# Start-up path of the two-layer LoRA kernel: the first W1 block loaded, transposed and split in halves, with the B0 preparation semaphores merged

A Trainium2 kernel in raw Bass, reviewed for correctness before it was run.

## The reference

~~~python
import numpy as np
import jax
import jax.numpy as jnp
def _softmax(x, axis=-1):
    return jax.nn.softmax(x, axis=axis)
def _gelu(x):
    return jax.nn.gelu(x, approximate=True)
def _silu(x):
    return jax.nn.silu(x)
def _sigmoid(x):
    return jax.nn.sigmoid(x)
def _layernorm(x, axis=-1, eps=1e-05):
    m = jnp.mean(x, axis=axis, keepdims=True)
    v = jnp.var(x, axis=axis, keepdims=True)
    return (x - m) / jnp.sqrt(v + eps)
def _scatter_add(tgt, idx, src, axis=0):
    return tgt.at[idx].add(src)
def _segment_sum(src, seg, n):
    return jax.ops.segment_sum(src, seg, n)
kernel_name = 'mk_cond_resid_d2_seqx_r4_ffe75e'
def setup_inputs(seed: int=0):
    np.random.seed(seed)
    _w = jnp.asarray
    def _rec_inputs():
        import jax
        import jax.numpy as jnp
        _rk = jax.random.key(seed)
        x = -0.000125 + 0.9999 * jax.random.normal(jax.random.fold_in(_rk, 1), (8, 256, 1024), jnp.float32)
        _lenS = 256 - jax.random.randint(jax.random.fold_in(_rk, 7), (8,), 0, max(1, 256 // 4) + 1, jnp.int32)
        _lenS2 = 256 - jax.random.randint(jax.random.fold_in(_rk, 8), (8,), 0, max(1, 256 // 4) + 1, jnp.int32)
        itok_B_0_2 = jax.random.randint(jax.random.fold_in(_rk, 11), (8,), 0, 3, jnp.int32)
        itok_B_0_23 = jax.random.randint(jax.random.fold_in(_rk, 12), (8,), 0, 24, jnp.int32)
        return (x, itok_B_0_2, itok_B_0_23)
    x, itok_B_0_2, itok_B_0_23 = _rec_inputs()
    def _L0_cond_setup():
        import jax, jax.numpy as jnp
        import numpy as np
        B, S, D_IN, D_OUT = (4, 512, 1024, 1024)
        R, NUM_LABELERS = (32, 5)
        LORA_SCALING = 16 / 32
        key = jax.random.key(seed)
        k1, k2, k3, k4, k5 = jax.random.split(key, 5)
        x = jax.random.normal(k1, (B, S, D_IN), dtype=jnp.float32)
        labeler_index = jax.random.randint(k2, (B,), 0, NUM_LABELERS, dtype=jnp.int64)
        W = jax.random.normal(k3, (D_OUT, D_IN), dtype=jnp.float32) * 0.02
        lora_A = jax.random.normal(k4, (NUM_LABELERS, D_IN, R), dtype=jnp.float32) * 0.02
        lora_B_w = jax.random.normal(k5, (D_OUT, R), dtype=jnp.float32) * 0.02
        return {'x': x, 'labeler_index': labeler_index, 'W': W, 'lora_A': lora_A, 'lora_B_w': lora_B_w}
    _L0_cond_all = _L0_cond_setup()
    _L0_cond_in = {k: v for k, v in _L0_cond_all.items() if k in ('W', 'lora_A', 'lora_B_w')}
    del _L0_cond_all
    def _L1_cond_setup():
        import jax, jax.numpy as jnp
        import numpy as np
        R = 16
        ALPHA = 32
        SCALING = ALPHA / R
        SLOTS = 32
        IN_F = 1024
        OUT_F = 1024
        B, T = (8, 256)
        key = jax.random.key(seed)
        k1, k2, k3, k4, k5, k6 = jax.random.split(key, 6)
        x = jax.random.normal(k1, (B, T, IN_F), dtype=jnp.float32)
        adapter_mapping = jax.random.randint(k2, (B,), 0, SLOTS, dtype=jnp.int32)
        W = jax.random.normal(k3, (OUT_F, IN_F), dtype=jnp.float32) * 0.02
        b = jax.random.normal(k4, (OUT_F,), dtype=jnp.float32) * 0.02
        lora_As = jax.random.normal(k5, (SLOTS, IN_F, R), dtype=jnp.float32) * 0.02
        lora_Bs = jax.random.normal(k6, (SLOTS, R, OUT_F), dtype=jnp.float32) * 0.02
        return {'x': x, 'adapter_mapping': adapter_mapping, 'W': W, 'b': b, 'lora_As': lora_As, 'lora_Bs': lora_Bs}
    _L1_cond_all = _L1_cond_setup()
    _L1_cond_in = {k: v for k, v in _L1_cond_all.items() if k in ('W', 'b', 'lora_As', 'lora_Bs')}
    del _L1_cond_all
    return {'x': x, 'itok_B_0_2': itok_B_0_2, 'itok_B_0_23': itok_B_0_23, 'L0_cond_W': _L0_cond_in['W'], 'L0_cond_lora_A': _L0_cond_in['lora_A'], 'L0_cond_lora_B_w': _L0_cond_in['lora_B_w'], 'L1_cond_W': _L1_cond_in['W'], 'L1_cond_b': _L1_cond_in['b'], 'L1_cond_lora_As': _L1_cond_in['lora_As'], 'L1_cond_lora_Bs': _L1_cond_in['lora_Bs']}
def reference(x, itok_B_0_2, itok_B_0_23, L0_cond_W, L0_cond_lora_A, L0_cond_lora_B_w, L1_cond_W, L1_cond_b, L1_cond_lora_As, L1_cond_lora_Bs):
    import jax
    import jax.numpy as jnp
    def _L0_cond_ref(x, labeler_index, W, lora_A, lora_B_w):
        import jax, jax.numpy as jnp
        import numpy as np
        B, S, D_IN, D_OUT = (4, 512, 1024, 1024)
        R, NUM_LABELERS = (32, 5)
        LORA_SCALING = 16 / 32
        base = jnp.einsum('bsi,oi->bso', x, W)
        labelers_A = lora_A[labeler_index]
        low = jnp.einsum('bsi,bir->bsr', x, labelers_A)
        delta = jnp.einsum('bsr,or->bso', low, lora_B_w) * LORA_SCALING
        return base + delta
    def _L1_cond_ref(x, adapter_mapping, W, b, lora_As, lora_Bs):
        import jax, jax.numpy as jnp
        import numpy as np
        R = 16
        ALPHA = 32
        SCALING = ALPHA / R
        SLOTS = 32
        IN_F = 1024
        OUT_F = 1024
        B, T = (8, 256)
        base_out = jnp.einsum('bti,oi->bto', x, W) + b
        A = lora_As[adapter_mapping]
        Bm = lora_Bs[adapter_mapping]
        lora_h = jnp.einsum('bti,bir->btr', x, A)
        lora_out = jnp.einsum('btr,bro->bto', lora_h, Bm)
        return base_out + lora_out * SCALING
    x = x + _L0_cond_ref(x, itok_B_0_2, L0_cond_W, L0_cond_lora_A, L0_cond_lora_B_w)
    x = x + _L1_cond_ref(x, itok_B_0_23, L1_cond_W, L1_cond_b, L1_cond_lora_As, L1_cond_lora_Bs)
    return x
_drawn_inputs = setup_inputs
def setup_inputs(seed=0):
    import zlib
    import numpy as np
    out = dict(_drawn_inputs(seed))
    spreads = {}
    factors = {'L1_cond_b': 5.047}
    for name, (base, spread) in spreads.items():
        noise = np.random.default_rng([zlib.crc32(name.encode()), seed]).standard_normal(out[name].shape)
        drawn = base * np.exp(spread * noise) if base else spread * noise
        out[name] = jnp.asarray(drawn.astype(out[name].dtype))
    for name, factor in factors.items():
        out[name] = (out[name] * factor).astype(out[name].dtype)
    return out
~~~

## The kernel before

This version passed the check below.

Parts that the change does not touch are left out, as marked.

~~~python
from contextlib import ExitStack
import concourse.bass as bass
from concourse import mybir
F32 = mybir.dt.float32
F32R = mybir.dt.float32r
BF16 = mybir.dt.bfloat16
I32 = mybir.dt.int32
ALU = mybir.AluOpType
COPY = mybir.ActivationFunctionType.Copy
P = 128
LORA0_SCALE = 16 / 32
LORA1_SCALE = 32 / 16
def two_layer_lora_kernel(nc, x, label0, slot1, w0, a0, b0w, w1, bias, a1, b1, out):
    B, S, D = x.shape
    NL, _, R0 = a0.shape
    NS, _, R1 = a1.shape
    KT = D // P
    CH = S
    G1 = B * R1
    H = D // 2
    HK = KT // 2
    GR = P // 32
    assert (S, D, R0, R1, B) == (256, 1024, 32, 16, 8)
    base = (nc.sbuf_base + 31) // 32 * 32
    SLOT = HK * H * 4
    EYE = 23 * SLOT
    INDEX = EYE + P * 4
    B0A1 = INDEX + 256
    U = B0A1 + 1280
    P_HI = U + 3 * S * 4
    P_LO = P_HI + D * 4
# ... lines 32 to 34 left out
    CT = B0_RAW + 12 * R0 * 4
    C = CT + 3 * H * 4
# ... lines 37 to 70 left out
    vt4, vt4_lo, vt4_hi = big("vt4", 22, F32), big("vt4_lo", 22), big("vt4_hi", 7)
    raw = at("raw", [P, KT * CH], F32, 5 * SLOT)
    xt = at("xt", [P, 4, HK, P], F32, 10 * SLOT)
    lhs = at("lhs", [P, 16, KT, CH], F32R, 6 * SLOT)
    lhs_lo, lhs_hi = lhs[:, 0, :, :], lhs[:, 15, :, :]
    s_sum = at("s_sum", [P, 4, HK, P], F32, 8 * SLOT)
# ... lines 77 to 85 left out
    b0a1_parts = at("b0a1_parts", [P, G1], F32R, 4 * SLOT)
    b0a1_all = at("b0a1_all", [R0, G1], F32, B0A1 + P * 4)
    b0_st = at("b0_st", [P, 12, P], F32R, B0_ST)
    b0_raw = at("b0_raw", [P, 12, R0], F32, B0_RAW)
    a1_raw = at("a1_raw", [P, KT, B, R1], F32, CT)
    a1_st = at("a1_st", [P, KT, 2, G1], F32R, C)
    a1_hi, a1_lo = a1_st[:, :, 0, :], a1_st[:, :, 1, :]
    a1d_hi = at("a1d_hi", [P, HK, G1], F32R, B1_RAW)
    a1d = at("a1d", [P, HK, G1], F32, B1_RAW + HK * G1 * 4)
    a1d_lo = at("a1d_lo", [P, HK, G1], F32R, B1_RAW + HK * G1 * 4)
    ct = at("ct", [G1, D], F32, CT)
    q_part = at("q_part", [R0, H], F32, CT + D * 4)
    q = at("q", [R0, H], F32, U + S * 4)
    c_hi = at("c_hi", [P, KT, G1], F32R, C)
    c_lo = at("c_lo", [P, KT, G1], F32R, C + KT * G1 * 4)
    ac = at("ac", [P, KT, P], F32R, B0_ST)
    a0_raw = at("a0_raw", [P, KT, R0], F32, B0_RAW)
    u_st = at("u_st", [P, S], F32R, U)
    u_sum = at("u_sum", [64, S], F32, U + S * 4)
# ... lines 105 to 107 left out
    e_p = at("e_p", [P, H], F32R, P_LO + H * 4)
    e_hi = at("e_hi", [P, H], F32R, B0_ST + KT * P * 4)
    bias_mask = at("bias_mask", [P, 1], F32, B0A1 + 1024)
    low_mask = at("low_mask", [P, 1], F32, B0A1 + 1056)
    u_part = at("u_part", [64, S], F32, U + 2 * S * 4)
    p_hi = at("p_hi", [P, D], F32R, P_HI)
    b1_raw = at("b1_raw", [P, D], F32, B1_RAW)
    m1_sum = at("m1_sum", [P, H], F32, CT)
    u2_sum = at("u2_sum", [P, H], F32, CT + H * 4)
    z_sum = at("z_sum", [P, H], F32, CT + 2 * H * 4)
    with ExitStack() as ctx:
        bank = [ctx.enter_context(nc.psum_tensor(f"bank{n}", [P, 512], F32)) for n in range(8)]
        def sem(name):
            return ctx.enter_context(nc.semaphore(name))
        index_in = sem("index_in")
        n11_in = [sem(f"n11_in{j}") for j in range(HK)]
        n21_in = [sem(f"n21_in{j}") for j in range(HK)]
        n22_in = [sem(f"n22_in{j}") for j in range(2)]
        n12_in = [sem(f"n12_in{j}") for j in range(2)]
        a11_in = [sem(f"a11_in{j}") for j in range(HK)]
        a12_in = [sem(f"a12_in{j}") for j in range(HK)]
        a22_in = [sem(f"a22_in{j}") for j in range(2)]
        a21_in = [sem(f"a21_in{j}") for j in range(2)]
        b0_in, a1_in, bias_in = sem("b0_in"), sem("a1_in"), sem("bias_in")
        x_in, a0_in, b1_in = sem("x_in"), sem("a0_in"), sem("b1_in")
        y_out = [sem(f"y_out{n}") for n in range(4)]
        index_steps = sem("index_steps")
        eye_steps = sem("eye_steps")
        zeroed = sem("zeroed")
        b0s_made, b0_hi_made, b0_lo_made = sem("b0s_made"), sem("b0_hi_made"), sem("b0_lo_made")
        a1d_made, a1_hi_made, a1_lo_made = sem("a1d_made"), sem("a1_hi_made"), sem("a1_lo_made")
        q_done, q_part_made, q_made = sem("q_done"), sem("q_part_made"), sem("q_made")
        p_q_made, p_ql_made = sem("p_q_made"), sem("p_ql_made")
        b0a1_done, b0a1_part_made, b0a1_all_made = sem("b0a1_done"), sem("b0a1_part_made"), sem("b0a1_all_made")
        b0a1_hi_made, b0a1_lo_made = sem("b0a1_hi_made"), sem("b0a1_lo_made")
        ct_done, ct_made, ct_turned = sem("ct_done"), sem("ct_made"), sem("ct_turned")
        c_hi_made, c_lo_made = sem("c_hi_made"), sem("c_lo_made")
        T22_AT, T12_AT, T21_AT = (4, 5, 8, 9), (6, 7, 10, 11), (12, 13, 14, 15)
        n_eyed, w0_eyed, turned = sem("n_eyed"), sem("w0_eyed"), sem("turned")
        w1_made, w1_hi_made, w1_lo_made = sem("w1_made"), sem("w1_hi_made"), sem("w1_lo_made")
        w0_hi_made, w0_lo_made = sem("w0_hi_made"), sem("w0_lo_made")
        t_hi_made, t_lo_made = sem("t_hi_made"), sem("t_lo_made")
        T3_AT, T2_AT, T1_AT, T4_AT = 0, 2, 4, 6
        vs_hi_made, vs_lo_made = sem("vs_hi_made"), sem("vs_lo_made")
        S3_AT, S2_AT, S1_AT, S4_AT = 0, 2, 4, 6
# ... lines 153 to 183 left out
        BANK_A, BANK_B, BANK_C, BANK_D, BANK_E, U_BANK = bank[:6]
        LOW = bank[0:4]
        HIGH = [bank[5], bank[4], bank[7], bank[6]]
        TURN_BANK = [bank[n] for n in (6, 7, 4, 5, 6, 7, 4, 5, 6, 7, 4, 6, 7, 4, 6, 7)]
        TURNED_THERE = {2: 0, 4: 0, 5: 1, 6: 2, 7: 3, 8: 4, 9: 5, 10: 6, 11: 8, 12: 9, 13: 10, 14: 11, 15: 12}
        FIRST_BANK = [TURN_BANK[0], TURN_BANK[2]]
        Q_BANK = [bank[5], bank[6]]
        C_BANK = [bank[4], bank[5]]
        B0A1_BANK = bank[7]
        HALF_BANK = [bank[6], bank[7]]
        CT_BANK = [bank[4], bank[7]]
        C11, C12, C21, C22 = range(4)
        halves = [slice(0, H), slice(H, D)]
        ROW_TILE = {C11: 0, C12: 0, C21: 1, C22: 1}
        HALF = {C11: 0, C12: 1, C21: 0, C22: 1}
        PAIR = [slice(0, 2), slice(2, 4)]
        sides = [slice(0, H // 2), slice(H // 2, H)]
        def quarter(t, g):
            return t[:, HK * (g % 2):HK * (g % 2) + HK, P * (g // 2):P * (g // 2) + P]
        def last_half(h):
            dst = out[B - 1, :, sides[h]].rearrange("(p odd) i -> odd p i", odd=2)
            return dst[0], y[:, C11, sides[h]]
        def both_parts(k):
            return lhs[:, 0:16:15, k, :]
        @block.sync
        def _(sp):
            w0_v = w0.rearrange("(b j p) (a i) -> p b j a i", b=2, p=P, a=2)
            w1_v = w1.rearrange("(n t p) (b j k) -> p n t b j k", n=2, p=P, b=2, k=P)
            def load_a(tile, a, b, j, there):
                sp.dma_start(tile[:, j, :], w0_v[:, b, j, a, :]).then_inc(there, 16)
            def load_n(tile, n, b, j, there):
                sp.dma_start(tile[:, j, :, :], w1_v[:, n, :, b, j, :]).then_inc(there, 16)
            for j in range(HK):
                load_n(n11, 0, 0, j, n11_in[j])
                load_a(a11, 0, 0, j, a11_in[j])
                if j == 2:
                    sp.dma_start(index[0:1, 0:B], label0.rearrange("(o b) -> o b", o=1)).then_inc(index_in, 16)
                    sp.dma_start(index[0:1, B:2 * B], slot1.rearrange("(o b) -> o b", o=1)).then_inc(index_in, 16)
            for h in range(2):
                for j in range(2 * h, 2 * h + 2):
                    load_n(n22, 1, 1, j, n22_in[h])
                for j in range(2 * h, 2 * h + 2):
                    load_n(n12, 1, 0, j, n12_in[h])
                for j in range(2 * h, 2 * h + 2):
                    load_a(a21, 1, 0, j, a21_in[h])
                if h == 0:
                    sp.dma_start(b0_raw[:, 0:KT, :], b0w.rearrange("(t p) r -> p t r", p=P)).then_inc(b0_in, 16)
            for j in range(HK):
                load_a(a22, 1, 1, j, a22_in[j // 2])
            for j in range(HK):
                load_n(n21, 0, 1, j, n21_in[j])
            for j in range(HK):
                load_a(a12, 0, 1, j, a12_in[j])
# ... lines 237 to 242 left out
                for g in range(GR):
                    src = x[bass.DynSlice(b, 1), :, :].rearrange("o (sl sb) (t i) -> sl (o sb t) i", sl=32, i=P)
                    sp.dma_start(raw[32 * g:32 * g + 32, :].rearrange("p (st r) -> p st r", r=32),
                                 src[:, :, 32 * g:32 * g + 32]).then_inc(x_in, 16)
            def load_a0(b):
                lab = sp.value_load(index_ok[0:1, bass.DynSlice(b, 1)], min_val=0, max_val=NL - 1)
                src = a0[bass.DynSlice(lab, 1), :, :].rearrange("o (t p) k -> p (o t) k", p=P)
                sp.dma_start(a0_raw[:, :, :], src).then_inc(a0_in, 16)
            def load_b1(b):
                which = sp.value_load(index_ok[0:1, bass.DynSlice(b + B, 1)], min_val=0, max_val=NS - 1)
                src = b1[bass.DynSlice(which, 1), :, :].rearrange("o r n -> (o r) n")
                for row in (96, 96 + R1):
                    sp.dma_start(b1_raw[row:row + R1, :], src).then_inc(b1_in, 16)
                for n in range(4):
                    sp.dma_start(e_raw[32 * n:32 * n + R1, :], src[:, halves[HALF[n]]]).then_inc(b1_in, 16)
            sp.wait_ge(b0_lo_made, 1)
            load_a0(0)
            sp.wait_ge(q_done, 1)
            load_x(0)
            sp.wait_ge(zeroed, 3)
            for n in range(4):
                for row in (32 * n + R1, 32 * n + R1 + 1):
                    src = bias.rearrange("(o n) -> o n", o=1)[:, halves[HALF[n]]]
                    sp.dma_start(e_raw[row:row + 1, :], src).then_inc(bias_in, 16)
            sp.wait_ge(ct_done, 2)
            load_b1(0)
            sp.wait_ge(xt_made, 4)
            load_x(1)
            def store(b, n):
                sp.wait_ge(c_made[n], b + 1)
                dst = out[bass.DynSlice(b, 1), :, H * (n % 2):H * (n % 2) + H].rearrange(
# ... lines 274 to 303 left out
        def _(pool):
# ... lines 305 to 311 left out
            def add_eye_n(tile, j, made):
                tt(tile[:, j, j, :], tile[:, j, j, :], eye[:, :], ALU.add, made)
            def add_eye_a(tile, j, made):
                part = tile[:, j, P * j:P * j + P]
                tt(part, part, eye[:, :], ALU.add, made)
            pool.wait_ge(a11_in[0], 16)
            add_eye_a(a11, 0, w0_eyed)
            pool.wait_ge(n_eyed, 1)
            for j in range(1, HK):
                pool.wait_ge(n11_in[j], 16)
                add_eye_n(n11, j, n_eyed)
                if j == 1:
                    pool.wait_ge(w0_eyed, 2)
                else:
                    pool.wait_ge(a11_in[j], 16)
                    add_eye_a(a11, j, w0_eyed)
            pool.wait_ge(w0_eyed, HK)
            nc.gpsimd.memset(b0_st[:, :, :].bitcast(F32), 0.0).then_inc(zeroed, 1)
            pool.wait_ge(zeroed, 1)
            nc.gpsimd.memset(u_st[32:64, :].bitcast(F32), 0.0).then_inc(zeroed, 1)
# ... lines 332 to 354 left out
            def adapter_columns(b):
                cols = bass.DynSlice(b * R1, R1)
                for at_col in (R0, R0 + R1):
                    nc.gpsimd.tensor_copy(ac[:, :, at_col:at_col + R1],
                                          c_hi[:, :, cols].bitcast(F32)).then_inc(ac_c_made, 1)
                    nc.gpsimd.tensor_copy(ac[:, :, 64 + at_col:64 + at_col + R1],
                                          c_lo[:, :, cols].bitcast(F32)).then_inc(ac_c_made, 1)
            def b0a1_columns(b):
                part = b0a1_parts[:, bass.DynSlice(b * R1, R1)]
                for at_col in (R0, R0 + R1):
                    nc.gpsimd.tensor_copy(b0a1[:, at_col:at_col + R1], part.bitcast(F32)).then_inc(ac_c_made, 1)
            pool.wait_ge(c_lo_made, 2)
# ... lines 367 to 384 left out
        def _(act):
            def copy(out_ap, in_ap, made, scale=1.0):
                nc.scalar.activation(out_ap, in_ap, COPY, scale=scale).then_inc(made, 1)
            def high(tile, of, part, made):
                copy(tile[:, part, :], of[:, part, :], made)
            def bank_copy(tile, m, ps, made):
                copy(tile[:, m, :], ps[:, :], made)
            def a11_high(j):
                act.wait_ge(a11_in[j], 16)
                act.wait_ge(w0_eyed, j + 1)
                high(a11_hi, a11, j, w0_hi_made)
            def b11_high(j):
                act.wait_ge(turned, j + 1)
                bank_copy(b11_hi, j, TURN_BANK[j], w1_hi_made)
            def b11_copy(j):
                act.wait_ge(w1_lo_made, j + 2)
                bank_copy(b11, j, TURN_BANK[j], w1_made)
            act.wait_ge(turned, 1)
            copy(b11_hi[:, 0, sides[0]], FIRST_BANK[0][:, sides[0]], w1_hi_made)
            for h in range(2):
                act.wait_ge(w1_lo_made, h + 1)
                copy(b11[:, 0, sides[h]], FIRST_BANK[h][:, sides[h]], w1_made)
            b11_high(1)
            b11_copy(1)
            act.wait_ge(w0_hi_made, 3)
            for j in range(2, HK):
                a11_high(j)
                b11_high(j)
            for j in range(2, HK):
                b11_copy(j)
            def b22_copies(h):
                for j in range(2 * h, 2 * h + 2):
                    act.wait_ge(turned, T22_AT[j] + 1)
                    bank_copy(b22, j, TURN_BANK[T22_AT[j]], w1_made)
            def s3_high(h):
                act.wait_ge(s3_made, h + 1)
                high(s3_hi, s3, PAIR[h], vs_hi_made)
            def t3_high(h):
                act.wait_ge(t3_made, 2 * h + 2)
                high(t3_hi, t3, PAIR[h], t_hi_made)
            b22_copies(0)
            act.wait_ge(b0_in, 16)
            act.wait_ge(zeroed, 1)
            act.wait_ge(b0s_made, 1)
            copy(b0_st[:, :, 0:R0], b0_raw[:, :, :], b0_hi_made)
            s3_high(0)
            t3_high(0)
            b22_copies(1)
            for m in range(HK):
                act.wait_ge(v_done, M1 + m + 1)
                bank_copy(m1, m, LOW[m], vm1_made)
            s3_high(1)
            t3_high(1)
            def s2_t2_high(h):
                act.wait_ge(t2_made, h + 1)
                high(t2_hi, t2, PAIR[h], t_hi_made)
                act.wait_ge(s2_made, h + 1)
                high(s2_hi, s2, PAIR[h], vs_hi_made)
            act.wait_ge(turned, T22_AT[HK - 1] + 1)
            s2_t2_high(0)
# ... lines 445 to 450 left out
            for j in range(HK):
                act.wait_ge(turned, T21_AT[j] + 1)
                bank_copy(b21_hi, j, TURN_BANK[T21_AT[j]], w1_hi_made)
                bank_copy(b21, j, TURN_BANK[T21_AT[j]], w1_made)
            act.wait_ge(v_done, M6 + HK)
# ... lines 456 to 461 left out
            def p_high(h):
                act.wait_ge(q_made, h + 1)
                copy(p_hi[0:R0, halves[h]], q[:, :], p_q_made)
                copy(p_hi[64:64 + R0, halves[h]], q[:, :], p_q_made)
            q_half(0)
            for h in range(2):
                high(b22_hi, b22, PAIR[h], w1_hi_made)
            act.wait_ge(a1d_made, 1)
            copy(a1d_hi[:, :, :], a1d[:, :, :], a1_hi_made, LORA1_SCALE)
# ... lines 471 to 474 left out
            for h in range(2):
                high(s1_hi, s1, PAIR[h], vs_hi_made)
            act.wait_ge(b0a1_done, 1)
            copy(q_part[:, 0:G1], B0A1_BANK[64:96, 0:G1], b0a1_part_made, LORA0_SCALE)
            act.wait_ge(vs_lo_made, S2_AT + 2)
            for h in range(2):
                act.wait_ge(s4_made, h + 1)
                high(s4_hi, s4, PAIR[h], vs_hi_made)
            act.wait_ge(b0a1_all_made, 2)
            q_half(1)
# ... lines 485 to 487 left out
            for h in range(2):
                act.wait_ge(w0_eyed, HK + 2 * h + 2)
                high(a22_hi, a22, PAIR[h], w0_hi_made)
            def v11_high(m):
                act.wait_ge(v11_made, m + 1)
                copy(v11_hi[:, m, :], v11[:, m, :], v11_hi_made)
            for h in range(2):
                high(t1_hi, t1, PAIR[h], t_hi_made)
            for m in range(HK - 1):
                v11_high(m)
# ... lines 498 to 550 left out
            def batch(b, first, final):
# ... lines 552 to 564 left out
                act.wait_ge(u_sum_made, b + 1)
                copy(u_st[0:R0, :], u_sum[0:R0, :], u0_hi_made)
                copy(u_st[96:96 + R0, :], u_sum[0:R0, :], u0_hi_made)
                if not final:
                    a_high(b + 1, 0)
# ... lines 570 to 607 left out
            batch(B - 1, False, True)
        @block.vector
        def _(dve):
            def tt(out_ap, one, other, op, made):
                nc.vector.tensor_tensor(out_ap, one, other, op).then_inc(made, 1)
            def low(tile, of, hi, part, made):
                tt(tile[:, part, :], of[:, part, :], hi[:, part, :].bitcast(F32), ALU.subtract, made)
            def adapter_numbers():
                dve.wait_ge(index_in, 32)
                nc.vector.tensor_copy(index_f[:, :], index[:, :]).then_inc(index_steps, 1)
                dve.wait_ge(index_steps, 1)
                for n, (lo, hi) in ((NL, (0, B)), (NS, (B, 2 * B))):
                    last = nc.vector.tensor_scalar(index_wrap[:, lo:hi], index_f[:, lo:hi], 0.0, float(n),
                                                   ALU.is_lt, ALU.mult)
                last.then_inc(index_steps, 1)
                dve.wait_ge(index_steps, 2)
                tt(index_f[:, :], index_f[:, :], index_wrap[:, :], ALU.add, index_steps)
                dve.wait_ge(index_steps, 3)
                for n, (lo, hi) in ((NL, (0, B)), (NS, (B, 2 * B))):
                    last = nc.vector.tensor_scalar(index_ok[:, lo:hi], index_f[:, lo:hi], 0.0, float(n - 1),
                                                   ALU.max, ALU.min)
                last.then_inc(index_steps, 1)
            def b11_low(j):
                dve.wait_ge(w1_hi_made, j + 2)
                tt(b11_lo[:, j, :], TURN_BANK[j][:, :], b11_hi[:, j, :].bitcast(F32), ALU.subtract, w1_lo_made)
            def a11_low(j):
                dve.wait_ge(w0_hi_made, j + 2)
                low(a11_lo, a11, a11_hi, j, w0_lo_made)
            dve.wait_ge(eye_steps, 2)
            dve.wait_ge(n11_in[0], 16)
            tt(n11[:, 0, 0, :], n11[:, 0, 0, :], eye[:, :], ALU.add, n_eyed)
            def a11_high(j, cols):
                nc.vector.tensor_copy(a11_hi[:, j, cols], a11[:, j, cols]).then_inc(w0_hi_made, 1)
            dve.wait_ge(half_turned, 1)
            nc.vector.tensor_copy(b11_hi[:, 0, sides[1]], FIRST_BANK[1][:, sides[1]]).then_inc(w1_hi_made, 1)
            for j in range(2):
                dve.wait_ge(a11_in[j], 16)
                if j == 0:
                    a11_high(0, sides[1])
                else:
                    part = a11[:, j, P * j:P * j + P]
                    tt(part, part, eye[:, :], ALU.add, w0_eyed)
                dve.wait_ge(w0_eyed, j + 1)
                a11_high(j, slice(0, H) if j else sides[0])
                if j == 0:
                    dve.wait_ge(w1_hi_made, 2)
                    for h in range(2):
                        tt(b11_lo[:, 0, sides[h]], FIRST_BANK[h][:, sides[h]], b11_hi[:, 0, sides[h]].bitcast(F32),
                           ALU.subtract, w1_lo_made)
                else:
                    b11_low(j)
                a11_low(j)
            adapter_numbers()
            for j in range(2, HK):
                a11_low(j)
                b11_low(j)
            def b0_sum():
                dve.wait_ge(b0_in, 16)
                tt(b0_raw[:, KT:12, :], b0_raw[:, 0:HK, :], b0_raw[:, HK:KT, :], ALU.add, b0s_made)
            def b0_low():
                dve.wait_ge(b0s_made, 1)
                dve.wait_ge(b0_hi_made, 1)
                tt(b0_st[:, :, 64:64 + R0], b0_raw[:, :, :], b0_st[:, :, 0:R0].bitcast(F32), ALU.subtract, b0_lo_made)
            def t1_sum(j):
                dve.wait_ge(w1_made, j + 2)
                tt(t1[:, j, :], TURN_BANK[T12_AT[j]][:, :], b11[:, j, :], ALU.subtract, t1_made)
            def t3_sum(j):
                dve.wait_ge(turned, T12_AT[j] + 1)
                dve.wait_ge(w1_made, HK + j + 2)
                tt(t3[:, j, :], TURN_BANK[T12_AT[j]][:, :], b22[:, j, :], ALU.subtract, t3_made)
            def t3_low(h):
                dve.wait_ge(t_hi_made, T3_AT + h + 1)
                low(t3_lo, t3, t3_hi, PAIR[h], t_lo_made)
            def s3_low(h):
                dve.wait_ge(vs_hi_made, S3_AT + h + 1)
                low(s3_lo, s3, s3_hi, PAIR[h], vs_lo_made)
            def v11_low(m):
                dve.wait_ge(v11_hi_made, m + 1)
                low(v11_lo, v11, v11_hi, m, v11_lo_made)
            def q_half(h):
                dve.wait_ge(q_part_made, h + 1)
                if h:
                    dve.wait_ge(p_q_made, 2)
                nc.vector.scalar_tensor_tensor(out=q[:, :], in0=Q_BANK[h][0:R0, :], scalar=LORA0_SCALE,
                                               in1=q_part[:, :], op0=ALU.mult, op1=ALU.add).then_inc(q_made, 1)
            def p_low(h):
                dve.wait_ge(p_q_made, 2 * h + 2)
                tt(p_hi[96:128, halves[h]], q[:, :], p_hi[0:R0, halves[h]].bitcast(F32), ALU.subtract, p_ql_made)
            def s3_sum(h):
                dve.wait_ge(turned, 2 * h + 2)
                dve.wait_ge(w0_eyed, HK)
                dve.wait_ge(a21_in[h], 32)
                tt(s3[:, PAIR[h], :], a21[:, PAIR[h], :], a11[:, PAIR[h], :], ALU.subtract, s3_made)
            def s1_sum(h):
                dve.wait_ge(w0_eyed, HK + 2 * h + 2)
                dve.wait_ge(s3_made, h + 1)
                tt(s1[:, PAIR[h], :], a21[:, PAIR[h], :], a22[:, PAIR[h], :], ALU.add, s1_made)
            def t2_sum(h):
                dve.wait_ge(t1_made, 2 * h + 2)
                tt(t2[:, PAIR[h], :], b22[:, PAIR[h], :], t1[:, PAIR[h], :], ALU.subtract, t2_made)
            def s2_sum(h):
                dve.wait_ge(s1_made, h + 1)
                tt(s2[:, PAIR[h], :], s1[:, PAIR[h], :], a11[:, PAIR[h], :], ALU.subtract, s2_made)
            def t2_low(h):
                dve.wait_ge(t_hi_made, T2_AT + h + 1)
                low(t2_lo, t2, t2_hi, PAIR[h], t_lo_made)
            def s2_low(h):
                dve.wait_ge(vs_hi_made, S2_AT + h + 1)
                low(s2_lo, s2, s2_hi, PAIR[h], vs_lo_made)
            def s1_low(h):
                dve.wait_ge(vs_hi_made, S1_AT + h + 1)
                dve.wait_ge(s2_made, h + 1)
                low(s1_lo, s1, s1_hi, PAIR[h], vs_lo_made)
            def a22_low(h):
                dve.wait_ge(w0_hi_made, 2 * HK + h + 2)
                dve.wait_ge(s1_made, h + 1)
                low(a22_lo, a22, a22_hi, PAIR[h], w0_lo_made)
            def b22_low(h):
                dve.wait_ge(w1_hi_made, 2 * HK + h + 2)
                dve.wait_ge(t2_made, h + 1)
                low(b22_lo, b22, b22_hi, PAIR[h], w1_lo_made)
            def s4_sum(h):
                dve.wait_ge(s2_made, h + 1)
                dve.wait_ge(w0_lo_made, HK + 2 * h + 2)
                tt(s4[:, PAIR[h], :], s2[:, PAIR[h], :], a12[:, PAIR[h], :], ALU.subtract, s4_made)
            def t4_sum(h):
                dve.wait_ge(t2_made, h + 1)
                dve.wait_ge(w1_made, 2 * HK + 2 * h + 3)
                tt(t4[:, PAIR[h], :], b21[:, PAIR[h], :], t2[:, PAIR[h], :], ALU.subtract, t4_made)
            s3_sum(0)
            b0_sum()
# ... lines 739 to 761 left out
            nc.vector.scalar_tensor_tensor(out=a1_lo[:, :, :], in0=raw_a1, scalar=LORA1_SCALE,
                                           in1=a1_hi[:, :, :].bitcast(F32), op0=ALU.mult,
                                           op1=ALU.subtract).then_inc(a1_lo_made, 1)
            tt(a1d[:, :, :], raw_a1[:, HK:KT, :], raw_a1[:, 0:HK, :], ALU.subtract, a1d_made)
            def b21_low(j):
# ... lines 767 to 785 left out
            nc.vector.scalar_tensor_tensor(out=a1d_lo[:, :, :], in0=a1d[:, :, :], scalar=LORA1_SCALE,
                                           in1=a1d_hi[:, :, :].bitcast(F32), op0=ALU.mult,
                                           op1=ALU.subtract).then_inc(a1_lo_made, 1)
            dve.wait_ge(b0a1_part_made, 1)
            nc.vector.scalar_tensor_tensor(out=b0a1_all[:, :], in0=B0A1_BANK[0:R0, 0:G1], scalar=LORA0_SCALE,
                                           in1=q_part[:, 0:G1], op0=ALU.mult, op1=ALU.add).then_inc(b0a1_all_made, 1)
            dve.wait_ge(b0a1_all_made, 1)
            nc.vector.scalar_tensor_tensor(out=b0a1_all[:, :], in0=B0A1_BANK[0:R0, G1:2 * G1], scalar=LORA0_SCALE,
                                           in1=b0a1_all[:, :], op0=ALU.mult, op1=ALU.add).then_inc(b0a1_all_made, 1)
            s1_low(0)
            s1_low(1)
# ... lines 797 to 870 left out
            def b1_low(b):
                dve.wait_ge(b1_hi_made, 2 * b + 2)
                nc.vector.scalar_tensor_tensor(out=e_p[:, :], in0=e_hi[:, :].bitcast(F32), scalar=bias_mask[:, 0:1],
                                               in1=e_raw[:, :], op0=ALU.mult, op1=ALU.add).then_inc(b1_lo_made, 1)
            def a_low(b, g):
                dve.wait_ge(a_hi_made[g], b + 1)
# ... lines 877 to 895 left out
            def u_low(b):
                dve.wait_ge(u_hi_made, b + 1)
                nc.vector.scalar_tensor_tensor(out=u_st[32:64, :], in0=hh[32:64, :].bitcast(F32),
                                               scalar=low_mask[32:64, 0:1], in1=u_sum[32:64, :], op0=ALU.mult,
                                               op1=ALU.add).then_inc(u_lo_made, 1)
            for g in range(4):
                a_low(0, g)
# ... lines 903 to 1029 left out
        def _(pe):
            def mm(ps, lhsT, rhs, start, stop, more=False):
                return nc.tensor.matmul(ps, lhsT, rhs, start=start, stop=stop, skip_group_check=more)
            def warm_up(turns, cols=H // 2):
                ones = nc.const_aps.tensor(1.0, [P, cols], BF16)
                for n in range(turns):
# ... lines 1036 to 1038 left out
            taken = ([(w1_made, j + 2) for j in range(HK)] + [(w1_made, HK + 2), (w1_made, HK + 3)]
                     + [(t1_made, 1), (t1_made, 2)] + [(w1_made, HK + 4), (w1_made, HK + 5)]
                     + [(t1_made, 3), (t1_made, 4)] + [(w1_lo_made, HK + 2)])
            def turn(tile, j, n, eyed=0):
                ps = TURN_BANK[n]
# ... lines 1044 to 1050 left out
            def turn_b11(j):
                pe.wait_ge(n11_in[j], 16)
                turn(n11, j, j, j + 1)
            def turn_b22(j):
                pe.wait_ge(n22_in[j // 2], 32)
# ... lines 1056 to 1071 left out
            A11, A12, A22 = (a11_hi, a11_lo), (a12_hi, a12_lo), (a22_hi, a22_lo)
            B11, B21, B22 = (b11_hi, b11_lo), (b21_hi, b21_lo), (b22_hi, b22_lo)
            S1, S2, S3, S4 = (s1_hi, s1_lo), (s2_hi, s2_lo), (s3_hi, s3_lo), (s4_hi, s4_lo)
            T1, T2, T3, T4 = (t1_hi, t1_lo), (t2_hi, t2_lo), (t3_hi, t3_lo), (t4_hi, t4_lo)
            def vm1_high(j):
                pe.wait_ge(w1_hi_made, j + 2)
                if j > 0:
                    pe.wait_ge(w0_hi_made, j + 2)
                for m in (2, 3, 0, 1) if j == 0 else range(HK):
                    if j == 0 and m in (0, 2):
                        pe.wait_ge(w0_hi_made, 2 - m // 2)
                    mm(LOW[m][:, :], row_tile(a11_hi, j, m), b11_hi[:, j, :], j == 0, False)
                pe.wait_ge(w1_lo_made, j + 2)
                for m in range(HK):
                    mm(LOW[m][:, :], row_tile(a11_hi, j, m), b11_lo[:, j, :], False, False)
            def vm1_low(j):
                pe.wait_ge(w0_lo_made, j + 1)
                for m in range(HK):
                    last = mm(LOW[m][:, :], row_tile(a11_lo, j, m), b11_hi[:, j, :], False, j == HK - 1)
                    if j == HK - 1:
                        last.then_inc(v_done, 1)
            def by_halves(h, a, b, m, done):
                for j in (2 * h, 2 * h + 1):
                    last = step(LOW[m], a, b, j, m, False, j == HK - 1, True)
                if h == 1:
                    last.then_inc(done, 1)
            def q_step(ps, k, b, j, start, stop):
                mm(ps[:, :], b0_st[:, k, :], b[0][:, j, :], start, False)
                return mm(ps[:, :], b0_st[:, k, :], b[1][:, j, :], False, stop)
            def c_step(ps, a, b, j, start, stop):
                mm(ps[:, :], a[0], b[0][:, j, :], start, False)
                mm(ps[:, :], a[0], b[1][:, j, :], False, False)
                return mm(ps[:, :], a[1], b[0][:, j, :], False, stop)
            def c_first(half, b):
                for j in range(HK):
                    k = HK * half + j
                    last = c_step(C_BANK[0], (a1_hi[:, k, :], a1_lo[:, k, :]), b, j, k == 0, k == KT - 1)
                return last
            warm_up(14)
            pe.wait_ge(eye_steps, 2)
            pe.wait_ge(n11_in[0], 16)
            for t in (2, 3, 1, 0):
                if t == 0:
                    pe.wait_ge(n_eyed, 1)
                last = nc.tensor.transpose(FIRST_BANK[t // 2][:, P * t:P * t + P], n11[:, 0, t, :], eye[:, :])
                if t == 3:
                    last.then_inc(half_turned, 1)
            last.then_inc(turned, 1)
            warm_up(5, P)
            vm1_high(0)
            turn_b11(1)
            vm1_low(0)
            vm1_high(1)
            turn_b11(2)
            turn_b11(3)
            vm1_low(1)
            vm1_high(2)
            turn_b22(0)
            turn_b22(1)
            turn_b12(0)
            turn_b12(1)
            vm1_low(2)
            vm1_high(3)
            turn_b22(2)
            turn_b22(3)
            vm1_low(3)
            pe.wait_ge(b0_lo_made, 1)
            pe.wait_ge(t1_made, 2)
            for j in range(HK):
                q_step(Q_BANK[0], j, B11, j, j == 0, False)
            turn_b12(2)
            turn_b12(3)
            for h in range(2):
                pe.wait_ge(vs_lo_made, S3_AT + h + 1)
                pe.wait_ge(t_lo_made, T3_AT + h + 1)
                for m in range(HK):
                    if h == 0:
                        pe.wait_ge(vm1_made, m + 1)
                    by_halves(h, S3, T3, m, v_done)
            for h in range(2):
                pe.wait_ge(vs_lo_made, S2_AT + h + 1)
                pe.wait_ge(t_lo_made, T2_AT + h + 1)
# ... lines 1154 to 1162 left out
            for j in range(HK):
                pe.wait_ge(w1_lo_made, HK + j + 2)
                last = q_step(Q_BANK[0], HK + j, B21, j, False, j == HK - 1)
            last.then_inc(q_done, 1)
# ... lines 1167 to 1170 left out
            c_first(1, A12).then_inc(ct_done, 1)
            for k in range(KT):
                last = mm(B0A1_BANK[:, 0:2 * G1], b0_st[:, k, :],
                          a1_st[:, k, :, :].rearrange("p part g -> p (part g)"), k == 0, k == KT - 1)
            last.then_inc(b0a1_done, 1)
            for j in range(HK):
                q_step(Q_BANK[1], j, T3, j, j == 0, False)
            pe.wait_ge(w1_lo_made, 2 * HK + 3)
            for j in range(HK):
                last = q_step(Q_BANK[1], KT + j, B22, j, False, j == HK - 1)
            last.then_inc(q_done, 1)
            for m in range(HK):
# ... lines 1183 to 1353 left out
_INS = ["x", "itok_B_0_2", "itok_B_0_23", "L0_cond_W", "L0_cond_lora_A", "L0_cond_lora_B_w",
        "L1_cond_W", "L1_cond_b", "L1_cond_lora_As", "L1_cond_lora_Bs"]
def kernel(**inputs):
# ... lines 1357 to 1363 left out
    for name in _INS:
        a = _np.ascontiguousarray(inputs[name])
        arrays[f"in_{name}"] = a
        args.append(nc.dram_tensor(f"in_{name}", a.shape, _mybir.dt.from_np(a.dtype), kind="ExternalInput").ap())
    out = nc.dram_tensor("out", inputs["x"].shape, _mybir.dt.float32, kind="ExternalOutput").ap()
# ... lines 1369 to 1372 left out
~~~

## The change

The first 128-column block of W1 arrives in two DMAs, so the first transposes can begin once half of it has landed. The tensor engine turns the first half, then the second. The Vector engine splits the first half into high and low parts while the second half is still loading and turning, and the Scalar engine takes the high part of the second half. The three B0 preparation semaphores become one step counter, and the warm-up matmul counts are retuned to the new timing.

~~~diff
--- before.py
+++ after.py
@@ -120,8 +120,9 @@
         def sem(name):
             return ctx.enter_context(nc.semaphore(name))
         index_in = sem("index_in")
         n11_in = [sem(f"n11_in{j}") for j in range(HK)]
+        n11_half_in = sem("n11_half_in")
         n21_in = [sem(f"n21_in{j}") for j in range(HK)]
         n22_in = [sem(f"n22_in{j}") for j in range(2)]
         n12_in = [sem(f"n12_in{j}") for j in range(2)]
         a11_in = [sem(f"a11_in{j}") for j in range(HK)]
@@ -133,9 +134,9 @@
         y_out = [sem(f"y_out{n}") for n in range(4)]
         index_steps = sem("index_steps")
         eye_steps = sem("eye_steps")
         zeroed = sem("zeroed")
-        b0s_made, b0_hi_made, b0_lo_made = sem("b0s_made"), sem("b0_hi_made"), sem("b0_lo_made")
+        b0_steps = sem("b0_steps")
         a1d_made, a1_hi_made, a1_lo_made = sem("a1d_made"), sem("a1_hi_made"), sem("a1_lo_made")
         q_done, q_part_made, q_made = sem("q_done"), sem("q_part_made"), sem("q_made")
         p_q_made, p_ql_made = sem("p_q_made"), sem("p_ql_made")
         b0a1_done, b0a1_part_made, b0a1_all_made = sem("b0a1_done"), sem("b0a1_part_made"), sem("b0a1_all_made")
@@ -213,9 +214,13 @@
                 sp.dma_start(tile[:, j, :], w0_v[:, b, j, a, :]).then_inc(there, 16)
             def load_n(tile, n, b, j, there):
                 sp.dma_start(tile[:, j, :, :], w1_v[:, n, :, b, j, :]).then_inc(there, 16)
             for j in range(HK):
-                load_n(n11, 0, 0, j, n11_in[j])
+                if j == 0:
+                    for h, there in ((0, n11_half_in), (1, n11_in[0])):
+                        sp.dma_start(n11[:, 0, PAIR[h], :], w1_v[:, 0, PAIR[h], 0, 0, :]).then_inc(there, 16)
+                else:
+                    load_n(n11, 0, 0, j, n11_in[j])
                 load_a(a11, 0, 0, j, a11_in[j])
                 if j == 2:
                     sp.dma_start(index[0:1, 0:B], label0.rearrange("(o b) -> o b", o=1)).then_inc(index_in, 16)
                     sp.dma_start(index[0:1, B:2 * B], slot1.rearrange("(o b) -> o b", o=1)).then_inc(index_in, 16)
@@ -254,9 +259,9 @@
                 for row in (96, 96 + R1):
                     sp.dma_start(b1_raw[row:row + R1, :], src).then_inc(b1_in, 16)
                 for n in range(4):
                     sp.dma_start(e_raw[32 * n:32 * n + R1, :], src[:, halves[HALF[n]]]).then_inc(b1_in, 16)
-            sp.wait_ge(b0_lo_made, 1)
+            sp.wait_ge(b0_steps, 3)
             load_a0(0)
             sp.wait_ge(q_done, 1)
             load_x(0)
             sp.wait_ge(zeroed, 3)
@@ -399,9 +404,10 @@
             def b11_copy(j):
                 act.wait_ge(w1_lo_made, j + 2)
                 bank_copy(b11, j, TURN_BANK[j], w1_made)
             act.wait_ge(turned, 1)
-            copy(b11_hi[:, 0, sides[0]], FIRST_BANK[0][:, sides[0]], w1_hi_made)
+            act.wait_ge(w1_hi_made, 1)
+            copy(b11_hi[:, 0, sides[1]], FIRST_BANK[1][:, sides[1]], w1_hi_made)
             for h in range(2):
                 act.wait_ge(w1_lo_made, h + 1)
                 copy(b11[:, 0, sides[h]], FIRST_BANK[h][:, sides[h]], w1_made)
             b11_high(1)
@@ -424,10 +430,10 @@
                 high(t3_hi, t3, PAIR[h], t_hi_made)
             b22_copies(0)
             act.wait_ge(b0_in, 16)
             act.wait_ge(zeroed, 1)
-            act.wait_ge(b0s_made, 1)
-            copy(b0_st[:, :, 0:R0], b0_raw[:, :, :], b0_hi_made)
+            act.wait_ge(b0_steps, 1)
+            copy(b0_st[:, :, 0:R0], b0_raw[:, :, :], b0_steps)
             s3_high(0)
             t3_high(0)
             b22_copies(1)
             for m in range(HK):
@@ -633,15 +639,21 @@
             def a11_low(j):
                 dve.wait_ge(w0_hi_made, j + 2)
                 low(a11_lo, a11, a11_hi, j, w0_lo_made)
             dve.wait_ge(eye_steps, 2)
-            dve.wait_ge(n11_in[0], 16)
+            dve.wait_ge(n11_half_in, 16)
             tt(n11[:, 0, 0, :], n11[:, 0, 0, :], eye[:, :], ALU.add, n_eyed)
             def a11_high(j, cols):
                 nc.vector.tensor_copy(a11_hi[:, j, cols], a11[:, j, cols]).then_inc(w0_hi_made, 1)
             dve.wait_ge(half_turned, 1)
-            nc.vector.tensor_copy(b11_hi[:, 0, sides[1]], FIRST_BANK[1][:, sides[1]]).then_inc(w1_hi_made, 1)
+            nc.vector.tensor_copy(b11_hi[:, 0, sides[0]], FIRST_BANK[0][:, sides[0]]).then_inc(w1_hi_made, 1)
+            def b11_first_low(h):
+                tt(b11_lo[:, 0, sides[h]], FIRST_BANK[h][:, sides[h]], b11_hi[:, 0, sides[h]].bitcast(F32),
+                   ALU.subtract, w1_lo_made)
             for j in range(2):
+                if j == 0:
+                    dve.wait_ge(w1_hi_made, 1)
+                    b11_first_low(0)
                 dve.wait_ge(a11_in[j], 16)
                 if j == 0:
                     a11_high(0, sides[1])
                 else:
@@ -650,11 +662,9 @@
                 dve.wait_ge(w0_eyed, j + 1)
                 a11_high(j, slice(0, H) if j else sides[0])
                 if j == 0:
                     dve.wait_ge(w1_hi_made, 2)
-                    for h in range(2):
-                        tt(b11_lo[:, 0, sides[h]], FIRST_BANK[h][:, sides[h]], b11_hi[:, 0, sides[h]].bitcast(F32),
-                           ALU.subtract, w1_lo_made)
+                    b11_first_low(1)
                 else:
                     b11_low(j)
                 a11_low(j)
             adapter_numbers()
@@ -662,13 +672,12 @@
                 a11_low(j)
                 b11_low(j)
             def b0_sum():
                 dve.wait_ge(b0_in, 16)
-                tt(b0_raw[:, KT:12, :], b0_raw[:, 0:HK, :], b0_raw[:, HK:KT, :], ALU.add, b0s_made)
+                tt(b0_raw[:, KT:12, :], b0_raw[:, 0:HK, :], b0_raw[:, HK:KT, :], ALU.add, b0_steps)
             def b0_low():
-                dve.wait_ge(b0s_made, 1)
-                dve.wait_ge(b0_hi_made, 1)
-                tt(b0_st[:, :, 64:64 + R0], b0_raw[:, :, :], b0_st[:, :, 0:R0].bitcast(F32), ALU.subtract, b0_lo_made)
+                dve.wait_ge(b0_steps, 2)
+                tt(b0_st[:, :, 64:64 + R0], b0_raw[:, :, :], b0_st[:, :, 0:R0].bitcast(F32), ALU.subtract, b0_steps)
             def t1_sum(j):
                 dve.wait_ge(w1_made, j + 2)
                 tt(t1[:, j, :], TURN_BANK[T12_AT[j]][:, :], b11[:, j, :], ALU.subtract, t1_made)
             def t3_sum(j):
@@ -1106,19 +1115,21 @@
                 for j in range(HK):
                     k = HK * half + j
                     last = c_step(C_BANK[0], (a1_hi[:, k, :], a1_lo[:, k, :]), b, j, k == 0, k == KT - 1)
                 return last
-            warm_up(14)
+            warm_up(11)
             pe.wait_ge(eye_steps, 2)
-            pe.wait_ge(n11_in[0], 16)
-            for t in (2, 3, 1, 0):
+            pe.wait_ge(n11_half_in, 16)
+            for t in (1, 0, 2, 3):
                 if t == 0:
                     pe.wait_ge(n_eyed, 1)
+                if t == 2:
+                    pe.wait_ge(n11_in[0], 16)
                 last = nc.tensor.transpose(FIRST_BANK[t // 2][:, P * t:P * t + P], n11[:, 0, t, :], eye[:, :])
-                if t == 3:
+                if t == 0:
                     last.then_inc(half_turned, 1)
             last.then_inc(turned, 1)
-            warm_up(5, P)
+            warm_up(8, P)
             vm1_high(0)
             turn_b11(1)
             vm1_low(0)
             vm1_high(1)
@@ -1134,9 +1145,9 @@
             vm1_high(3)
             turn_b22(2)
             turn_b22(3)
             vm1_low(3)
-            pe.wait_ge(b0_lo_made, 1)
+            pe.wait_ge(b0_steps, 3)
             pe.wait_ge(t1_made, 2)
             for j in range(HK):
                 q_step(Q_BANK[0], j, B11, j, j == 0, False)
             turn_b12(2)
~~~

## The check

The check is the build for the chip, then a run in the instruction-level simulator with its race detector on. The run must end, and the outputs must be finite and agree with the reference within bounds. The ways it can end:

A. it passes
B. a data race: two accesses to the same memory (SBUF, PSUM or DRAM) that nothing orders, a PSUM bank conflict among them
C. a semaphore race: a wait that different increments can meet, or an increment or clear that is not ordered with a wait and can change what the wait sees
D. deadlock or hang: instructions wait on each other for ever, whether the build finds the cycle, the simulator stops, or the run times out
E. NaN or inf turns up in an output or on the way
F. wrong values: finite, but they differ from the reference by more than the check allows
G. a read of memory that was never written or still holds another tile's data, or an access out of bounds
H. the build refuses the kernel: no space, an operand or instruction that the hardware rules do not allow, or a check of the builder such as low-precision accumulation
I. the chip stops the program with an error

## The review, before the run

**Split load.** `n11[:, 0, PAIR[h], :]` and `w1_v[:, 0, PAIR[h], 0, 0, :]` are both [128, 2, 128]. Each half has its own semaphore and one increment of 16. `PAIR` is defined before the sync block.
- The DVE add touches only `n11[:, 0, 0, :]`, which is in half 0, and waits `n11_half_in`.
- PE reads t=1 and t=0 after `n11_half_in`, with t=0 also after `n_eyed`. It reads t=2 and t=3 after `n11_in[0]`.
- While the second DMA is in flight, only columns of half 0 are touched.
- DVE no longer waits `n11_in[0]` itself. It is ordered after that DMA through PE's `turned`, ACT's wait on it, and `w1_hi_made` reaching 2.

**First banks.** `FIRST_BANK[0]` is bank 6 (t=0,1, columns 0–255) and `FIRST_BANK[1]` is bank 4 (t=2,3, columns 256–511).
- `half_turned` now sits on t=0, the second transpose into bank 6. PE completes in order, so both are done.
- `turned` sits on t=3.
- DVE copies `sides[0]` from bank 6 while PE writes bank 4.
- ACT copies `sides[1]` from bank 4 after `turned`. DVE may still be reading bank 6 for `b11_first_low(0)`, which is a different bank.
- `b11_first_low(1)` reads bank 4 only after `w1_hi_made` reaches 2, so ACT's read has ended.
- ACT's plain copies wait `w1_lo_made` 1 for bank 6 and 2 for bank 4, after DVE's last read of each.
- PE's next writes to banks 4 and 6 (turns 2 and 4) wait `taken[0]`, which is `w1_made` at 2 and follows all of these reads.

**`w1_hi_made`, the place deserving least trust.** Both DVE and ACT increment it, and DVE now waits for value 1. Without care, ACT's increment could meet that wait. The added `act.wait_ge(w1_hi_made, 1)` precedes ACT's copy, so 1 is always DVE's copy and 2 always ACT's. `b11_high(1)` makes 3. The later `j + 2` waits keep their meaning. `w1_lo_made` comes from DVE alone and still counts 2 for block 0.

**`b0_steps`.**
- `b0_sum` on DVE gives 1.
- ACT waits 1 and its copy gives 2.
- `b0_low` waits 2 and gives 3.
- PE and SP wait 3.

The chain is strictly ordered, so no wait can be met by the wrong increment. DVE's wait for 2 covers its own sum. Pool's memset of `b0_st` precedes through ACT's `zeroed` wait. `load_a0(0)` overwrites `b0_raw` only after both readers finish.

**Deadlock.** DVE adds the eye and waits `half_turned`. PE needs only `eye_steps`, the two DMAs and `n_eyed`. ACT needs `turned` and DVE's first copy. DVE then needs `a11_in[0]`, Pool's `w0_eyed` and ACT's copy. There is no cycle. `vm1_high(0)` still waits `w1_hi_made` 2, `w0_hi_made` 1 then 2, and `w1_lo_made` 2, all of which are reached.

**Early writes.** DVE now writes `b11_lo[:, 0, sides[0]]` before t=2 and t=3 are known to be read. If `b11_lo` shared the slot of `n11` at the same offsets, those bytes would be t=0,1, which are already consumed. The placement table is not shown.

**Warm-up.** Its target bank is not shown. The old version ran `warm_up(5, P)` beside readers of banks 4 and 6 and passed, and the same two banks are read now. Three extra turns add risk only if the bank depends on `n` in an odd way.

**Build.** One semaphore is added and two are removed. Every visible use of the old three names was replaced. A leftover use in omitted lines would be a changed line and would appear in the diff.

**Numerics.** The engines swap halves of the same high/low split, and the subtraction uses whatever high part was stored. The accumulation structure is unchanged.

A 93%, B 2.5%, C 2%, D 0.8%, E 0.2%, F 0.5%, G 0.4%, H 0.5%, I 0.1%.

Forecast: A

## The result

The version passed the check. It also gave the right result on a Trainium2 chip.

## An earlier try

An earlier version of this change failed with a semaphore race:

~~~text
SemaphoreRace: DVE (I-1082) waits for semaphore $162 w1_hi_made >= 1, which can be met by DVE (I-1080) (incremented it to 1) and also by Activation (I-710) (incremented it to 2): on hardware the wait may pass after either.
~~~

From that version to this one:

~~~diff
--- before.py
+++ after.py
@@ -399,18 +399,19 @@
                 act.wait_ge(w0_eyed, j + 1)
                 high(a11_hi, a11, j, w0_hi_made)
             def b11_high(j):
                 act.wait_ge(turned, j + 1)
                 bank_copy(b11_hi, j, TURN_BANK[j], w1_hi_made)
             def b11_copy(j):
                 act.wait_ge(w1_lo_made, j + 2)
                 bank_copy(b11, j, TURN_BANK[j], w1_made)
             act.wait_ge(turned, 1)
+            act.wait_ge(w1_hi_made, 1)
             copy(b11_hi[:, 0, sides[1]], FIRST_BANK[1][:, sides[1]], w1_hi_made)
             for h in range(2):
                 act.wait_ge(w1_lo_made, h + 1)
                 copy(b11[:, 0, sides[h]], FIRST_BANK[h][:, sides[h]], w1_made)
             b11_high(1)
             b11_copy(1)
             act.wait_ge(w0_hi_made, 3)
             for j in range(2, HK):
                 a11_high(j)
~~~

## Why

**The wait at one, `w1_hi_made`.** Two engines add to this semaphore at the start. DVE adds after `tensor_copy(b11_hi[:, 0, sides[0]], FIRST_BANK[0][:, sides[0]])`, and ACT adds after its copy of `sides[1]`. Before the change the first waits on it were for 2, by DVE and by PE in `vm1_high(0)`. A wait for 2 is met only when both copies are done, so the order of the two did not matter.

The change adds `dve.wait_ge(w1_hi_made, 1)`, and without a further order 1 can be reached by either engine. The earlier try shows the consequence. It differs only by the missing `act.wait_ge(w1_hi_made, 1)`, and it failed with "can be met by DVE (I-1080) (incremented it to 1) and also by Activation (I-710) (incremented it to 2)". DVE was first in that run; the detector refused it because nothing ordered the two.

ACT waited for `turned`, and DVE's copy followed `half_turned`. Neither orders ACT's increment after DVE's. Had ACT been first, `b11_first_low(0)` could start while DVE's own write of `b11_hi` was still in flight. The Trainium skill ("VectorE: DVE Perf Modes") says that a same-engine read after write needs a semaphore. The values this would give are not run. With the added line, 1 is always DVE's copy and 2 always ACT's.

**The split load.** Each half has its own semaphore. PE reads t=1 and t=0 after `pe.wait_ge(n11_half_in, 16)`, and t=2 and t=3 after `pe.wait_ge(n11_in[0], 16)`. The Trainium skill ("DMA: Bandwidth & Descriptors") says that two DMAs on one queue need not finish in order. DVE's eye add touches only `n11[:, 0, 0, :]`, in the first half, and t=0 waits for `n_eyed`.

**The PSUM banks.** `FIRST_BANK` is bank 6 for t=0,1 and bank 4 for t=2,3. Order and marker moved together: the loop is `(1, 0, 2, 3)` and the increment sits on `if t == 0`, the last write to bank 6. DVE then reads bank 6 while PE writes bank 4. Had DVE kept `sides[1]`, it would have read bank 4 under those transposes (not run).

ACT enters bank 4 after `turned`, and DVE enters it after `w1_hi_made` reaches 2. ACT's plain copies wait for `w1_lo_made` 1 and 2, and only DVE makes those two increments.

**The merged `b0_steps`.** The sum makes 1. ACT waits for 1 and makes 2. `b0_low` waits for 2 and makes 3. PE and SP wait for 3. Each increment stands behind a wait for the one before, so one counter can replace three. If ACT's copy did not wait for the sum, it could read the part of `b0_raw` that the sum writes, `b0_raw[:, KT:12, :]`, before it is written (not run).

**No cycle.** PE's t=0 needs DVE's add, which needs only `eye_steps` and the first DMA. DVE's first copy needs `half_turned` from t=0. ACT's new wait needs only that copy. DVE's wait for 2 comes after its copy in code order, so it cannot hold ACT back.

**Not settled.** The body of `turn`, the slot of `b11_lo` and the warm-up bank lie in omitted lines. The pass covers them as they stand, but does not show which line orders each. Whether the change made the kernel faster is not shown.

## On a chip

The version gave the right result on a Trainium2 chip; a simulator pass alone would leave open the chip's own timing. In the earlier try nothing ordered ACT's and DVE's copies, and the error says that on hardware the wait "may pass after either"; in this version the added wait orders them. That rests on the tool message. The Trainium skill ("PSUM — Partial Sum Buffer") adds that a bank collision on the chip raises an error and that colliding reads return wrong data; that DVE's first reads stay clear of PE's transposes rests on the bank split in the code.

## The review in hindsight

The forecast was right. The step that decided it was "The added `act.wait_ge(w1_hi_made, 1)` precedes ACT's copy, so 1 is always DVE's copy and 2 always ACT's." The review called this the place deserving least trust, and the earlier try failed there with only that line missing.

One argument is unsound. The review says of the removed semaphore names: "A leftover use in omitted lines would be a changed line and would appear in the diff." A leftover use would be an unchanged line, so the diff would not show it. The point was open at that step, and the build closed it by accepting the kernel.

The paragraph on early writes to `b11_lo` rests on a supposed slot. It was marked as such, and the pass, not the argument, settled it.

## What to carry to other kernels

When a new wait asks for a smaller count on a semaphore that two engines increment, check that the other engine's increment is ordered after the intended one. A wait for the full total needs no such order among the increments it counts, as long as no later increment can come before one of them, so code that was sound before can lose its footing when an early part of the work is released sooner. Here a wait by the second engine, before the instruction that makes its increment, fixed the meaning of the first two values. When several semaphores become one step counter, check that each increment stands behind a wait for the step before it.
